# A change to a kernel

A Trainium2 kernel in Tile for eight cores. Each change is traced through the code before it is run; then its result is given, and at the end why.

## The inputs

From the reference program:

~~~python
kernel_name = 'mk_xattn_ffn_d1_seqx_r8_871bef'
~~~

The reference program's inputs, by name, type and shape, before any split over the cores:

~~~text
x: bfloat16 [1, 1024, 128]
ctx_768: bfloat16 [1, 6404, 96]
L0_xattn_Wq: bfloat16 [128, 512]
L0_xattn_Wk: bfloat16 [96, 512]
L0_xattn_Wv: bfloat16 [96, 512]
L0_xattn_Wo: bfloat16 [512, 128]
L0_xattn_bo: bfloat16 [128]
L0_ffn_wf: bfloat16 [128, 128]
L0_ffn_uf: bfloat16 [128, 128]
L0_ffn_bf: bfloat16 [128]
L0_ffn_wi: bfloat16 [128, 128]
L0_ffn_ui: bfloat16 [128, 128]
L0_ffn_bi: bfloat16 [128]
L0_ffn_wc: bfloat16 [128, 128]
L0_ffn_uc: bfloat16 [128, 128]
L0_ffn_bc: bfloat16 [128]
L0_ffn_wo: bfloat16 [128, 128]
L0_ffn_uo: bfloat16 [128, 128]
L0_ffn_bo: bfloat16 [128]
L0_ffn_in_c: bfloat16 [128]
~~~

## The kernel

This version passes the check below.

~~~python
import concourse.bass as bass
from concourse import mybir
FP = mybir.dt.float32
BF = mybir.dt.bfloat16
ACT = mybir.ActivationFunctionType
ALU = mybir.AluOpType
H, DH, C, CK, NQ = 8, 64, 128, 96, 128
NKV = 6404
NT = 50
NL = NKV - NT * 128
EPS = 1e-5
PET = 8
def input_shard_spec():
    return {"x": (None, ("core_a", "core_b", "hbm"), None)}
def kernel(tc, ins, outs):
    nc = tc.nc
    out = outs[0]
    ctx = ins["ctx_768"][0]
    E = mybir.EngineType
    with tc.sbuf_pool(name="const", bufs=1) as cp, tc.sbuf_pool(name="work", bufs=1) as wp, \
         tc.sbuf_pool(name="pt", bufs=5) as ptp, \
         tc.manual_schedule(engines={E.PE, E.Activation, E.DVE, E.Pool, E.SP}):
        x_sb = cp.tile([128, C], BF, name="x_sb")
        wq_sb = cp.tile([C, 512], BF, name="wq_sb")
        wk_sb = cp.tile([CK, 512], BF, name="wk_sb")
        wv_sb = cp.tile([CK, 512], BF, name="wv_sb")
        wo_sb = cp.tile([128, 4, C], BF, name="wo_sb")
        ctxv = cp.tile([128, NT, CK + 1], BF, name="ctxv")
        lw = cp.tile([128, 8, 128], BF, name="lw")
        rows = cp.tile([128, 5, 128], BF, name="rows")
        c0b = cp.tile([128, 1], BF, name="c0b")
        ctxl = cp.tile([64, CK + 1], BF, name="ctxl")
        lT = cp.tile([CK, NL], BF, name="lT")
        ident = cp.tile([128, 128], BF, name="ident")
        mhalf = cp.tile([128, 1], FP, name="mhalf")
        ones = cp.tile([128, 128], BF, name="ones")
        fill = cp.tile([128, 512], BF, name="fill")
        ctxT = cp.tile([CK, NT, 128], BF, name="ctxT")
        ctx_r = ctx[0:NT * 128, :].rearrange("(p t) d -> p t d", t=NT)
        def load_ctx(eng, a, b):
            eng.dma_start(out=ctxv[:, a:b, 0:CK], in_=ctx_r[:, a:b, :])
        nc.sync.dma_start(out=wq_sb[:], in_=ins["L0_xattn_Wq"][:, :])
        nc.scalar.dma_start(out=x_sb[:], in_=ins["x"][0])
        nc.sync.dma_start(out=wk_sb[:], in_=ins["L0_xattn_Wk"][:, :])
        nc.vector.memset(fill[:], 0.0)
        nc.vector.memset(mhalf[:], -0.5)
        nc.vector.memset(ctxv[:, :, CK:CK + 1], 1.0)
        nc.vector.memset(ones[:], 1.0)
        nc.vector.memset(ctxl[:], 0.0)
        nc.gpsimd.memset(ident[:], 0.0)
        nc.gpsimd.affine_select(out=ident[:], in_=ident[:], pattern=[[-1, 128]], compare_op=ALU.not_equal,
                                fill=1.0, base=0, channel_multiplier=1)
        for a, b in [(0, 4), (4, 8)]:
            load_ctx(nc.sync, a, b)
        nc.sync.dma_start(out=wv_sb[:], in_=ins["L0_xattn_Wv"][:, :])
        nc.sync.dma_start(out=wo_sb[:], in_=ins["L0_xattn_Wo"][:, :].rearrange("(b p) c -> p b c", p=128))
        for a, b in [(8, 16), (16, 32), (32, 50)]:
            load_ctx(nc.sync, a, b)
        warm = wp.tile([128, 1], FP, name="warm")
        nc.scalar.activation(out=warm[:], in_=mhalf[:], func=ACT.Exp)
        def ln_stats(src, tag):
            st = wp.tile([128, 6], FP, name="st" + tag)
            mv = wp.tile([128, 2], FP, name="mv" + tag)
            rs = wp.tile([128, 1], FP, name="rs" + tag)
            nc.vector.bn_stats(out=st[:], in_=src)
            nc.vector.bn_aggr(out=mv[:], in_=st[:])
            ve = wp.tile([128, 1], FP, name="ve" + tag)
            nc.vector.tensor_scalar_add(ve[:], mv[:, 1:2], EPS)
            nc.gpsimd.tensor_tensor(out=rs[:], in0=ve[:], in1=mhalf[:], op=ALU.pow)
            return mv, rs
        def ln_apply(dst, src, mv, rs):
            nc.vector.tensor_scalar(out=dst, in0=src, scalar1=mv[:, 0:1], scalar2=rs[:],
                                    op0=ALU.subtract, op1=ALU.mult)
        wqT = [cp.tile([128, 2, C], BF, name="wqT%d" % i) for i in range(2)]
        wkT = cp.tile([128, 4, CK], BF, name="wkT")
        A = [cp.tile([C, 4, CK], BF, name="A%d" % r) for r in range(2)]
        qT = [cp.tile([CK, 512], BF, name="qT%d" % r) for r in range(2)]
        pre = tc.psum_pool(name="pre", bufs=1)
        pp = pre.__enter__()
        pct = [pp.tile([128, 1024], BF, name="pct%d" % i) for i in range(2)]
        pwq = [pp.tile([128, 1024], BF, name="pwq%d" % i) for i in range(2)]
        pxd = pp.tile([128, 512], FP, name="pxd")
        pwk = pp.tile([128, 8, 128], BF, name="pwk")
        pq = [pp.tile([128, 512], FP, name="pq%d" % i) for i in range(2)]
        pa = [pwq[r][:].bitcast(FP) for r in range(2)]
        def spin(n, w=128):
            for _ in range(n):
                nc.tensor.matmul(pxd[:, 0:w], lhsT=fill[:, 0:128], rhs=fill[:, 0:w], start=True, stop=True)
        spin(4, 512)
        spin(1)
        for i in range(2):
            for b in range(2):
                nc.tensor.transpose(pwq[i][:, b * C:(b + 1) * C], wq_sb[:, (2 * i + b) * 128:(2 * i + b + 1) * 128], ident[:])
            nc.scalar.copy(wqT[i][:].rearrange("p b c -> p (b c)"), pwq[i][:, 0:2 * C])
        spin(1)
        for b in range(4):
            nc.tensor.transpose(pwk[:, b, 0:CK], wk_sb[:, b * 128:(b + 1) * 128], ident[0:CK, 0:CK])
        spin(5)
        mv1, rs1 = ln_stats(x_sb[:], "1")
        xn = wp.tile([128, C], BF, name="xn")
        xnT = wp.tile([128, 128], BF, name="xnT")
        nc.vector.tensor_scalar_mul(wkT[:], pwk[:, 0:4, 0:CK], DH ** -0.5)
        for b in range(4):
            for r in range(2):
                nc.tensor.matmul(pa[r][:, b * CK:(b + 1) * CK], lhsT=wqT[b // 2][64 * r:64 * r + 64, b % 2, :],
                                 rhs=wkT[64 * r:64 * r + 64, b, :], start=True, stop=True)
        ln_apply(xn[:], x_sb[:], mv1, rs1)
        pxn = pq[1][:].bitcast(BF)[:, 0:128]
        nc.tensor.transpose(pxn, xn[:], ident[:])
        nc.scalar.copy(A[0][:].rearrange("p b d -> p (b d)"), pa[0][:, 0:4 * CK])
        nc.vector.tensor_copy(xnT[:], pxn)
        nc.vector.tensor_copy(A[1][:].rearrange("p b d -> p (b d)"), pa[1][:, 0:4 * CK])
        for t in range(2):
            nc.tensor.transpose(pct[1][0:CK, t * 128:(t + 1) * 128], ctxv[:, t, 0:CK], ident[:])
        nc.scalar.copy(ctxT[:, 0:2, :].rearrange("p t k -> p (t k)"), pct[1][0:CK, 0:256])
        spin(2)
        for r in range(2):
            for b in range(4):
                nc.tensor.matmul(pq[r][0:CK, b * NQ:(b + 1) * NQ], lhsT=A[r][:, b, :], rhs=xnT[:], start=True, stop=True)
            if r == 0:
                nc.scalar.copy(qT[0][:], pq[0][0:CK, :])
                for t in range(2, PET):
                    nc.tensor.transpose(pct[0][0:CK, (t - 2) * 128:(t - 1) * 128], ctxv[:, t, 0:CK], ident[:])
            else:
                nc.vector.tensor_copy(qT[1][:], pq[1][0:CK, :])
        nc.vector.tensor_copy(ctxT[:, 2:PET, :].rearrange("p t k -> p (t k)"), pct[0][0:CK, 0:128 * (PET - 2)])
        p0 = [ptp.tile([128, 512], BF, name="p0%d" % r, bufs=1) for r in range(2)]
        for r in range(2):
            nc.tensor.matmul(pq[r][:], lhsT=ctxT[:, 0, :], rhs=qT[r][:], start=True, stop=True)
            nc.scalar.activation(out=p0[r][:], in_=pq[r][:], func=ACT.Exp)
        pre.__exit__(None, None, None)
        for i, n in enumerate(("wf", "wi", "wc", "wo", "uf", "ui", "uc", "uo")):
            nc.sync.dma_start(out=lw[:, i, :], in_=ins["L0_ffn_" + n][:, :])
        nc.gpsimd.memset(rows[:], 0.0)
        for i, n in enumerate(("L0_ffn_bf", "L0_ffn_bi", "L0_ffn_bc", "L0_ffn_bo", "L0_xattn_bo")):
            nc.sync.dma_start(out=rows[0:1, i, :], in_=ins[n][:].unsqueeze(0))
        nc.sync.dma_start(out=c0b[:], in_=ins["L0_ffn_in_c"][:].unsqueeze(1))
        for g in range(2):
            for j in range(4):
                p0l = 32 * g + 16 * g + NL * j
                nc.sync.dma_start(out=ctxl[p0l:p0l + NL, 0:CK], in_=ctx[NT * 128:NKV, :])
        with nc.allow_non_contiguous_dma(reason="4 keys"):
            nc.sync.dma_start(out=lT[:], in_=ctx[NT * 128:NKV, :].rearrange("k d -> d k"))
        mask = cp.tile([64, 4], BF, name="mask")
        ctxlv = cp.tile([64, 4, CK + 1], BF, name="ctxlv")
        nc.gpsimd.memset(mask[:], 1.0)
        nc.gpsimd.memset(ctxl[:, CK:CK + 1], 1.0)
        for g in range(2):
            nc.gpsimd.affine_select(out=mask[32 * g:32 * g + 32, :], in_=mask[32 * g:32 * g + 32, :], pattern=[[-NL, 4]],
                                    compare_op=ALU.is_ge, fill=0.0, base=-16 * g, channel_multiplier=1)
            nc.gpsimd.affine_select(out=mask[32 * g:32 * g + 32, :], in_=mask[32 * g:32 * g + 32, :], pattern=[[NL, 4]],
                                    compare_op=ALU.is_ge, fill=0.0, base=NL - 1 + 16 * g, channel_multiplier=-1)
        nc.gpsimd.tensor_tensor(out=ctxlv[:], in0=ctxl[:].unsqueeze(1).to_broadcast([64, 4, CK + 1]),
                                in1=mask[:].unsqueeze(2).to_broadcast([64, 4, CK + 1]), op=ALU.mult)
        wvT = cp.tile([128, 4, CK], BF, name="wvT")
        W = cp.tile([CK, H, C], BF, name="W")
        accx = tc.psum_pool(name="acc", bufs=1, reuse_waits="tile")
        sx = tc.psum_pool(name="ps", bufs=3, reuse_waits="tile")
        accp = accx.__enter__()
        for i in range(2):
            accp.tile([128, 512], FP, name="hold%d" % i, tag="acc%d" % i)
        psp = sx.__enter__()
        def fold_a():
            for i in range(3):
                for j in range(4):
                    nc.vector.transpose(wvT[32 * j:32 * j + 32, :, 32 * i:32 * i + 32],
                                        wv_sb[32 * i:32 * i + 32, :].rearrange("p (b m) -> p b m", b=4)[:, :, 32 * j:32 * j + 32])
        def fold_b():
            pw2 = psp.tile([CK, 2, 4, C], FP, name="pw2", tag="s")
            for b in range(4):
                for r in range(2):
                    nc.tensor.matmul(pw2[:, r, b, :], lhsT=wvT[64 * r:64 * r + 64, b, :],
                                     rhs=wo_sb[64 * r:64 * r + 64, b, :], start=True, stop=True)
            nc.vector.tensor_copy(W[:, 0:4, :], pw2[:, 0])
            nc.vector.tensor_copy(W[:, 4:8, :], pw2[:, 1])
        def scores(t, split=False):
            s = psp.tile([128, H * NQ], FP, name="s", tag="s")
            if t == NT:
                for j in range(H):
                    nc.tensor.matmul(s[:, NL * j:NL * j + NL], lhsT=qT[j // 4][:, (j % 4) * NQ:(j % 4 + 1) * NQ], rhs=lT[:],
                                     start=True, stop=True)
                plq = ptp.tile([128, 32], BF, name="plq", bufs=1)
                p = ptp.tile([64, NQ], BF, name="pl", bufs=1)
                nc.scalar.activation(out=plq[:], in_=s[:, 0:NL * H], func=ACT.Exp)
                for i in range(4):
                    for g in range(2):
                        nc.vector.transpose(p[32 * g:32 * g + 32, 32 * i:32 * i + 32], plq[32 * i:32 * i + 32, :])
                return p
            for r in range(2):
                nc.tensor.matmul(s[:, r * 512:r * 512 + 512], lhsT=ctxT[:, t, :], rhs=qT[r][:], start=True, stop=True)
            if split:
                p2 = [ptp.tile([128, 512], BF, name="p2%d" % r, bufs=1) for r in range(2)]
                for r in range(2):
                    nc.scalar.activation(out=p2[r][:], in_=s[:, r * 512:r * 512 + 512], func=ACT.Exp)
                return lambda j: p2[j // 4][:, (j % 4) * NQ:(j % 4 + 1) * NQ]
            p = ptp.tile([128, H * NQ], BF, name="p", tag="p")
            nc.scalar.activation(out=p[:], in_=s[:], func=ACT.Exp)
            return lambda j: p[:, j * NQ:(j + 1) * NQ]
        acc = []
        def av(t, p, first, last):
            if first:
                acc.extend(accp.tile([128, 4, CK + 1], FP, name="acc%d" % i, tag="acc%d" % i) for i in range(2))
            if t == NT:
                for g in range(2):
                    nc.tensor.matmul(acc[g][:], lhsT=p[32 * g:32 * g + 32, :], rhs=ctxlv[32 * g:32 * g + 32],
                                     start=False, stop=False, skip_group_check=True)
                return
            for j in range(H):
                nc.tensor.matmul(acc[j // 4][:, j % 4, :], lhsT=p(j), rhs=ctxv[:, t, :],
                                 start=(first and j % 4 == 0), stop=last, skip_group_check=True)
        lwT = cp.tile([128, 8, 128], BF, name="lwT")
        c0 = cp.tile([128, 1], FP, name="c0")
        c0B = cp.tile([128, 128], BF, name="c0B")
        def dve_ctx(a, b):
            for i in range(4):
                for j in range(3):
                    nc.vector.transpose(ctxT[32 * j:32 * j + 32, a:b, 32 * i:32 * i + 32],
                                        ctxv[32 * i:32 * i + 32, a:b, 32 * j:32 * j + 32])
        def dve_weights():
            for i in range(4):
                for j in range(4):
                    nc.vector.transpose(lwT[32 * j:32 * j + 32, :, 32 * i:32 * i + 32],
                                        lw[32 * i:32 * i + 32, :, 32 * j:32 * j + 32])
            for a, b in ((0, 2), (4, 6), (7, 8)):
                nc.vector.tensor_scalar_mul(lwT[:, a:b, :], lwT[:, a:b, :], 0.5)
            nc.vector.tensor_scalar_mul(rows[0:1, 0:2, :], rows[0:1, 0:2, :], 0.5)
            nc.vector.tensor_copy(c0[:], c0b[:])
            nc.vector.tensor_copy(c0B[:], c0b[:].to_broadcast([128, 128]))
        order = list(range(45)) + [NT] + list(range(45, NT))
        LA = 3
        ps = {0: lambda j: p0[j // 4][:, (j % 4) * NQ:(j % 4 + 1) * NQ]}
        jobs = {0: lambda: dve_ctx(8, 11), 1: lambda: dve_ctx(11, 14), 2: lambda: dve_ctx(14, 20),
                3: lambda: dve_ctx(20, 26), 13: fold_a, 14: lambda: dve_ctx(26, 32), 22: fold_b,
                23: lambda: dve_ctx(32, 38), 24: lambda: dve_ctx(38, 44), 25: lambda: dve_ctx(44, 50), 26: dve_weights}
        N = len(order)
        for k in range(N):
            if k > 0:
                ps[k] = scores(order[k], split=(k == N - 1))
            if k in jobs:
                jobs[k]()
            if k >= LA:
                av(order[k - LA], ps.pop(k - LA), k == LA, False)
        ta = psp.tile([128, 2, 512], FP, name="ta", tag="s")
        pr = ta[:, 0, 0:C]
        pg = ta[:, 1, 0:384].rearrange("p (i q) -> p i q", i=3)
        for k in range(N - LA, N):
            av(order[k], ps.pop(k), False, k == N - 1)
        nc.tensor.matmul(pr, lhsT=ident[:], rhs=x_sb[:], start=True, stop=False)
        nc.tensor.matmul(pr, lhsT=ones[:], rhs=rows[:, 4, :], start=False, stop=False)
        tb = psp.tile([128, 2, 512], FP, name="tb", tag="s")
        tcc = psp.tile([128, 2, 512], FP, name="tcc", tag="s")
        pg1 = tcc[:, 1, 0:128]
        po = [tb[:, 0, 0:128].bitcast(BF), tcc[:, 0, 0:128].bitcast(BF)]
        for i in range(3):
            nc.tensor.matmul(pg[:, i, :], lhsT=lwT[:, 4 + i, :], rhs=c0B[:], start=(i == 0), stop=False,
                             skip_group_check=True)
            nc.tensor.matmul(pg[:, i, :], lhsT=rows[:, i, :], rhs=ones[:], start=False, stop=False,
                             skip_group_check=True)
        nc.tensor.matmul(pg1, lhsT=ones[:], rhs=rows[:, 3, :], start=True, stop=False)
        rec = [wp.tile([128, 4], FP, name="rec%d" % i) for i in range(2)]
        oh = [wp.tile([128, 2, CK], BF, name="oh%d" % i) for i in range(4)]
        ohT = [wp.tile([CK, 2, 128], BF, name="ohT%d" % i) for i in range(2)] + [wp.tile([CK, 4, 128], BF, name="ohT2")]
        ohTv = [ohT[0][:], ohT[1][:], ohT[2][:, 0:2, :], ohT[2][:, 2:4, :]]
        def norm(i):
            j = (2 * i) % 4
            nc.vector.tensor_tensor(out=oh[i][:], in0=acc[i // 2][:, j:j + 2, 0:CK],
                                    in1=rec[i // 2][:, j:j + 2].unsqueeze(2).to_broadcast([128, 2, CK]), op=ALU.mult)
        def flip(i):
            for b in range(2):
                nc.tensor.transpose(po[i][0:CK, b * 128:(b + 1) * 128], oh[i][:, b, :], ident[:])
        def proj(i):
            for b in range(2):
                nc.tensor.matmul(pr, lhsT=ohTv[i][:, b, :], rhs=W[:, 2 * i + b, :], start=False, stop=(i == 3 and b == 1))
        nc.vector.reciprocal(rec[0][:], acc[0][:, :, CK])
        norm(0)
        nc.vector.reciprocal(rec[1][:], acc[1][:, :, CK])
        norm(1)
        norm(2)
        norm(3)
        td = accp.tile([128, 1024], BF, name="td", tag="acc0")
        dm = accp.tile([128, 512], FP, name="dm", tag="acc1")
        po += [td[:, 0:256], td[:, 256:512]]
        def stir(n, w=512):
            for _ in range(n):
                nc.tensor.matmul(dm[:, 0:w], lhsT=fill[:, 0:128], rhs=fill[:, 0:w], start=True, stop=True)
        flip(0)
        flip(1)
        nc.scalar.copy(ohT[0][:].rearrange("p b q -> p (b q)"), po[0][0:CK, 0:256])
        nc.scalar.copy(ohT[1][:].rearrange("p b q -> p (b q)"), po[1][0:CK, 0:256])
        flip(2)
        flip(3)
        nc.vector.tensor_copy(ohT[2][:].rearrange("p b q -> p (b q)"), td[0:CK, 0:512])
        proj(0)
        proj(1)
        proj(2)
        proj(3)
        stir(6)
        mv2, rs2 = ln_stats(pr, "2")
        xc = wp.tile([128, C], BF, name="xc")
        x2n = wp.tile([128, C], BF, name="x2n")
        nc.vector.tensor_scalar(out=xc[:], in0=pr, scalar1=mv2[:, 0:1], scalar2=None, op0=ALU.subtract)
        nc.vector.tensor_scalar(out=x2n[:], in0=xc[:], scalar1=rs2[:], scalar2=None, op0=ALU.mult)
        p6 = td[:, 512:640]
        nc.tensor.transpose(p6, x2n[:], ident[:])
        x2T = wp.tile([128, 128], BF, name="x2T")
        nc.vector.tensor_copy(x2T[:], p6)
        stir(1, 256)
        for i in range(3):
            nc.tensor.matmul(pg[:, i, :], lhsT=lwT[:, i, :], rhs=x2T[:], start=False, stop=True, skip_group_check=True)
        nc.tensor.matmul(pg1, lhsT=x2T[:], rhs=lwT[:, 3, :], start=False, stop=False)
        stir(2)
        gf = wp.tile([128, 128], FP, name="gf")
        gi = wp.tile([128, 2, 128], FP, name="gi")
        nc.scalar.activation(out=gi[:], in_=pg[:, 1:3, :], func=ACT.Tanh)
        nc.scalar.activation(out=gf[:], in_=pg[:, 0, :], func=ACT.Tanh)
        ig = wp.tile([128, 128], BF, name="ig")
        fc = wp.tile([128, 128], BF, name="fc")
        nc.vector.scalar_tensor_tensor(out=ig[:], in0=gi[:, 0, :], scalar=1.0, in1=gi[:, 1, :], op0=ALU.add, op1=ALU.mult)
        nc.vector.tensor_scalar(out=fc[:], in0=gf[:], scalar1=1.0, scalar2=c0[:], op0=ALU.add, op1=ALU.mult)
        nc.tensor.matmul(pg1, lhsT=ig[:], rhs=lwT[:, 7, :], start=False, stop=False)
        nc.tensor.matmul(pg1, lhsT=fc[:], rhs=lwT[:, 7, :], start=False, stop=True)
        ht = wp.tile([128, 128], FP, name="ht")
        nc.scalar.activation(out=ht[:], in_=pg1, func=ACT.Tanh)
        y = wp.tile([128, 128], BF, name="y")
        nc.vector.tensor_add(y[:], ht[:], pr)
        sx.__exit__(None, None, None)
        accx.__exit__(None, None, None)
        every = wp.tile([128, 8, C], BF, name="every")
        with tc.collective(replica_groups=[list(range(8))], shared_outs=[every[:]], sems=1) as cc:
            (recv,) = cc.sems
            cc.remote_dma_broadcast_einops(every[:], y[:], remote_sem=recv, repeat="R (a j) f -> S (R a) j f", sizes={"j": 8})
            cc.wait_inc(recv, 16, acquire=[every[:]])
        nc.sync.dma_start(out=out[0].rearrange("(p j) f -> p j f", j=8), in_=every[:])
~~~

## The check

Each version is built for the chip and then run in the instruction-level simulator with its race detector on. The run must end, and the outputs must be finite and agree with the reference within bounds. A version can fail by a data race, a semaphore race, a deadlock, NaN or inf, wrong values, a read of memory that it has not written, or a refusal by the build. The simulator fills memory that was never written with NaN and refuses most reads of bytes that still belong to an earlier tile. Tile gives a tile its slot at its first write; tiles of one tag take their slots in the order in which the code first writes them, while other ready work may be reordered; a deadlock over slots is found when the kernel is built.

## Change 1, to the kernel above

~~~diff
--- before.py
+++ after.py
@@ -9,6 +9,7 @@
 NT = 50
 NL = NKV - NT * 128
 EPS = 1e-5
+L_MIN, L_MAX = 1e-25, 1e30
 PET = 8
 def input_shard_spec():
     return {"x": (None, ("core_a", "core_b", "hbm"), None)}
@@ -58,7 +59,7 @@
             load_ctx(nc.sync, a, b)
         warm = wp.tile([128, 1], FP, name="warm")
         nc.scalar.activation(out=warm[:], in_=mhalf[:], func=ACT.Exp)
-        def ln_stats(src, tag):
+        def ln_stats(src, tag, pool=True):
             st = wp.tile([128, 6], FP, name="st" + tag)
             mv = wp.tile([128, 2], FP, name="mv" + tag)
             rs = wp.tile([128, 1], FP, name="rs" + tag)
@@ -66,7 +67,11 @@
             nc.vector.bn_aggr(out=mv[:], in_=st[:])
             ve = wp.tile([128, 1], FP, name="ve" + tag)
             nc.vector.tensor_scalar_add(ve[:], mv[:, 1:2], EPS)
-            nc.gpsimd.tensor_tensor(out=rs[:], in0=ve[:], in1=mhalf[:], op=ALU.pow)
+            if pool:
+                nc.gpsimd.tensor_tensor(out=rs[:], in0=ve[:], in1=mhalf[:], op=ALU.pow)
+            else:
+                nc.scalar.sqrt(rs[:], ve[:])
+                nc.vector.reciprocal(rs[:], rs[:])
             return mv, rs
         def ln_apply(dst, src, mv, rs):
             nc.vector.tensor_scalar(out=dst, in0=src, scalar1=mv[:, 0:1], scalar2=rs[:],
@@ -197,8 +202,8 @@
             nc.scalar.activation(out=p[:], in_=s[:], func=ACT.Exp)
             return lambda j: p[:, j * NQ:(j + 1) * NQ]
         acc = []
-        def av(t, p, first, last):
-            if first:
+        def av(t, p, first, last, again=False):
+            if first and not again:
                 acc.extend(accp.tile([128, 4, CK + 1], FP, name="acc%d" % i, tag="acc%d" % i) for i in range(2))
             if t == NT:
                 for g in range(2):
@@ -240,89 +245,160 @@
                 jobs[k]()
             if k >= LA:
                 av(order[k - LA], ps.pop(k - LA), k == LA, False)
+        y = wp.tile([128, 128], BF, name="y")
+        ok = wp.tile([128, H], BF, name="ok")
+        good = wp.tile([1, 1], mybir.dt.int32, name="good")
+        def finish(ta, tag, fast):
+            pr = ta[:, 0, 0:C]
+            pg = ta[:, 1, 0:384].rearrange("p (i q) -> p i q", i=3)
+            nc.tensor.matmul(pr, lhsT=ident[:], rhs=x_sb[:], start=True, stop=False)
+            nc.tensor.matmul(pr, lhsT=ones[:], rhs=rows[:, 4, :], start=False, stop=False)
+            tb = psp.tile([128, 2, 512], FP, name="tb" + tag, tag="s")
+            tcc = psp.tile([128, 2, 512], FP, name="tcc" + tag, tag="s")
+            pg1 = tcc[:, 1, 0:128]
+            po = [tb[:, 0, 0:128].bitcast(BF), tcc[:, 0, 0:128].bitcast(BF)]
+            for i in range(3):
+                nc.tensor.matmul(pg[:, i, :], lhsT=lwT[:, 4 + i, :], rhs=c0B[:], start=(i == 0), stop=False,
+                                 skip_group_check=True)
+                nc.tensor.matmul(pg[:, i, :], lhsT=rows[:, i, :], rhs=ones[:], start=False, stop=False,
+                                 skip_group_check=True)
+            nc.tensor.matmul(pg1, lhsT=ones[:], rhs=rows[:, 3, :], start=True, stop=False)
+            rec8 = wp.tile([128, H], FP, name="rec8" + tag)
+            rec = [rec8[:, 0:4], rec8[:, 4:8]]
+            oh = [wp.tile([128, 2, CK], BF, name="oh%d" % i + tag) for i in range(4)]
+            ohT = [wp.tile([CK, 2, 128], BF, name="ohT%d" % i + tag) for i in range(2)] + [wp.tile([CK, 4, 128], BF, name="ohT2" + tag)]
+            ohTv = [ohT[0][:], ohT[1][:], ohT[2][:, 0:2, :], ohT[2][:, 2:4, :]]
+            def norm(i):
+                j = (2 * i) % 4
+                nc.vector.tensor_tensor(out=oh[i][:], in0=acc[i // 2][:, j:j + 2, 0:CK],
+                                        in1=rec[i // 2][:, j:j + 2].unsqueeze(2).to_broadcast([128, 2, CK]), op=ALU.mult)
+            def flip(i):
+                for b in range(2):
+                    nc.tensor.transpose(po[i][0:CK, b * 128:(b + 1) * 128], oh[i][:, b, :], ident[:])
+            def proj(i):
+                for b in range(2):
+                    nc.tensor.matmul(pr, lhsT=ohTv[i][:, b, :], rhs=W[:, 2 * i + b, :], start=False, stop=(i == 3 and b == 1))
+            nc.vector.reciprocal(rec[0], acc[0][:, :, CK])
+            norm(0)
+            nc.vector.reciprocal(rec[1], acc[1][:, :, CK])
+            norm(1)
+            norm(2)
+            norm(3)
+            td = accp.tile([128, 1024], BF, name="td" + tag, tag="acc0")
+            dm = accp.tile([128, 512], FP, name="dm" + tag, tag="acc1")
+            po += [td[:, 0:256], td[:, 256:512]]
+            def stir(n, w=512):
+                for _ in range(n if fast else 0):
+                    nc.tensor.matmul(dm[:, 0:w], lhsT=fill[:, 0:128], rhs=fill[:, 0:w], start=True, stop=True)
+            flip(0)
+            flip(1)
+            nc.scalar.copy(ohT[0][:].rearrange("p b q -> p (b q)"), po[0][0:CK, 0:256])
+            nc.scalar.copy(ohT[1][:].rearrange("p b q -> p (b q)"), po[1][0:CK, 0:256])
+            flip(2)
+            flip(3)
+            nc.vector.tensor_copy(ohT[2][:].rearrange("p b q -> p (b q)"), td[0:CK, 0:512])
+            if fast:
+                nc.vector.tensor_scalar(out=ok[:], in0=rec8[:], scalar1=1.0 / L_MAX, scalar2=None, op0=ALU.is_ge)
+                nc.vector.scalar_tensor_tensor(out=ok[:], in0=rec8[:], scalar=1.0 / L_MIN, in1=ok[:], op0=ALU.is_le, op1=ALU.mult)
+            proj(0)
+            proj(1)
+            proj(2)
+            proj(3)
+            if fast:
+                nc.tensor.matmul(dm[0:1, 0:H], lhsT=ones[:, 0:1], rhs=ok[:], start=True, stop=True)
+            stir(6)
+            mv2, rs2 = ln_stats(pr, "2" + tag, fast)
+            xc = wp.tile([128, C], BF, name="xc" + tag)
+            x2n = wp.tile([128, C], BF, name="x2n" + tag)
+            nc.vector.tensor_scalar(out=xc[:], in0=pr, scalar1=mv2[:, 0:1], scalar2=None, op0=ALU.subtract)
+            nc.vector.tensor_scalar(out=x2n[:], in0=xc[:], scalar1=rs2[:], scalar2=None, op0=ALU.mult)
+            if fast:
+                nc.vector.tensor_reduce(out=good[:], in_=dm[0:1, 0:H], axis=mybir.AxisListType.X, op=ALU.add)
+            p6 = td[:, 512:640]
+            nc.tensor.transpose(p6, x2n[:], ident[:])
+            x2T = wp.tile([128, 128], BF, name="x2T" + tag)
+            nc.vector.tensor_copy(x2T[:], p6)
+            stir(1, 256)
+            for i in range(3):
+                nc.tensor.matmul(pg[:, i, :], lhsT=lwT[:, i, :], rhs=x2T[:], start=False, stop=True, skip_group_check=True)
+            nc.tensor.matmul(pg1, lhsT=x2T[:], rhs=lwT[:, 3, :], start=False, stop=False)
+            stir(2)
+            gf = wp.tile([128, 128], FP, name="gf" + tag)
+            gi = wp.tile([128, 2, 128], FP, name="gi" + tag)
+            nc.scalar.activation(out=gi[:], in_=pg[:, 1:3, :], func=ACT.Tanh)
+            nc.scalar.activation(out=gf[:], in_=pg[:, 0, :], func=ACT.Tanh)
+            ig = wp.tile([128, 128], BF, name="ig" + tag)
+            fc = wp.tile([128, 128], BF, name="fc" + tag)
+            nc.vector.scalar_tensor_tensor(out=ig[:], in0=gi[:, 0, :], scalar=1.0, in1=gi[:, 1, :], op0=ALU.add, op1=ALU.mult)
+            nc.vector.tensor_scalar(out=fc[:], in0=gf[:], scalar1=1.0, scalar2=c0[:], op0=ALU.add, op1=ALU.mult)
+            nc.tensor.matmul(pg1, lhsT=ig[:], rhs=lwT[:, 7, :], start=False, stop=False)
+            nc.tensor.matmul(pg1, lhsT=fc[:], rhs=lwT[:, 7, :], start=False, stop=True)
+            ht = wp.tile([128, 128], FP, name="ht" + tag)
+            nc.scalar.activation(out=ht[:], in_=pg1, func=ACT.Tanh)
+            nc.vector.tensor_add(y[:], ht[:], pr)
         ta = psp.tile([128, 2, 512], FP, name="ta", tag="s")
-        pr = ta[:, 0, 0:C]
-        pg = ta[:, 1, 0:384].rearrange("p (i q) -> p i q", i=3)
         for k in range(N - LA, N):
             av(order[k], ps.pop(k), False, k == N - 1)
-        nc.tensor.matmul(pr, lhsT=ident[:], rhs=x_sb[:], start=True, stop=False)
-        nc.tensor.matmul(pr, lhsT=ones[:], rhs=rows[:, 4, :], start=False, stop=False)
-        tb = psp.tile([128, 2, 512], FP, name="tb", tag="s")
-        tcc = psp.tile([128, 2, 512], FP, name="tcc", tag="s")
-        pg1 = tcc[:, 1, 0:128]
-        po = [tb[:, 0, 0:128].bitcast(BF), tcc[:, 0, 0:128].bitcast(BF)]
-        for i in range(3):
-            nc.tensor.matmul(pg[:, i, :], lhsT=lwT[:, 4 + i, :], rhs=c0B[:], start=(i == 0), stop=False,
-                             skip_group_check=True)
-            nc.tensor.matmul(pg[:, i, :], lhsT=rows[:, i, :], rhs=ones[:], start=False, stop=False,
-                             skip_group_check=True)
-        nc.tensor.matmul(pg1, lhsT=ones[:], rhs=rows[:, 3, :], start=True, stop=False)
-        rec = [wp.tile([128, 4], FP, name="rec%d" % i) for i in range(2)]
-        oh = [wp.tile([128, 2, CK], BF, name="oh%d" % i) for i in range(4)]
-        ohT = [wp.tile([CK, 2, 128], BF, name="ohT%d" % i) for i in range(2)] + [wp.tile([CK, 4, 128], BF, name="ohT2")]
-        ohTv = [ohT[0][:], ohT[1][:], ohT[2][:, 0:2, :], ohT[2][:, 2:4, :]]
-        def norm(i):
-            j = (2 * i) % 4
-            nc.vector.tensor_tensor(out=oh[i][:], in0=acc[i // 2][:, j:j + 2, 0:CK],
-                                    in1=rec[i // 2][:, j:j + 2].unsqueeze(2).to_broadcast([128, 2, CK]), op=ALU.mult)
-        def flip(i):
-            for b in range(2):
-                nc.tensor.transpose(po[i][0:CK, b * 128:(b + 1) * 128], oh[i][:, b, :], ident[:])
-        def proj(i):
-            for b in range(2):
-                nc.tensor.matmul(pr, lhsT=ohTv[i][:, b, :], rhs=W[:, 2 * i + b, :], start=False, stop=(i == 3 and b == 1))
-        nc.vector.reciprocal(rec[0][:], acc[0][:, :, CK])
-        norm(0)
-        nc.vector.reciprocal(rec[1][:], acc[1][:, :, CK])
-        norm(1)
-        norm(2)
-        norm(3)
-        td = accp.tile([128, 1024], BF, name="td", tag="acc0")
-        dm = accp.tile([128, 512], FP, name="dm", tag="acc1")
-        po += [td[:, 0:256], td[:, 256:512]]
-        def stir(n, w=512):
-            for _ in range(n):
-                nc.tensor.matmul(dm[:, 0:w], lhsT=fill[:, 0:128], rhs=fill[:, 0:w], start=True, stop=True)
-        flip(0)
-        flip(1)
-        nc.scalar.copy(ohT[0][:].rearrange("p b q -> p (b q)"), po[0][0:CK, 0:256])
-        nc.scalar.copy(ohT[1][:].rearrange("p b q -> p (b q)"), po[1][0:CK, 0:256])
-        flip(2)
-        flip(3)
-        nc.vector.tensor_copy(ohT[2][:].rearrange("p b q -> p (b q)"), td[0:CK, 0:512])
-        proj(0)
-        proj(1)
-        proj(2)
-        proj(3)
-        stir(6)
-        mv2, rs2 = ln_stats(pr, "2")
-        xc = wp.tile([128, C], BF, name="xc")
-        x2n = wp.tile([128, C], BF, name="x2n")
-        nc.vector.tensor_scalar(out=xc[:], in0=pr, scalar1=mv2[:, 0:1], scalar2=None, op0=ALU.subtract)
-        nc.vector.tensor_scalar(out=x2n[:], in0=xc[:], scalar1=rs2[:], scalar2=None, op0=ALU.mult)
-        p6 = td[:, 512:640]
-        nc.tensor.transpose(p6, x2n[:], ident[:])
-        x2T = wp.tile([128, 128], BF, name="x2T")
-        nc.vector.tensor_copy(x2T[:], p6)
-        stir(1, 256)
-        for i in range(3):
-            nc.tensor.matmul(pg[:, i, :], lhsT=lwT[:, i, :], rhs=x2T[:], start=False, stop=True, skip_group_check=True)
-        nc.tensor.matmul(pg1, lhsT=x2T[:], rhs=lwT[:, 3, :], start=False, stop=False)
-        stir(2)
-        gf = wp.tile([128, 128], FP, name="gf")
-        gi = wp.tile([128, 2, 128], FP, name="gi")
-        nc.scalar.activation(out=gi[:], in_=pg[:, 1:3, :], func=ACT.Tanh)
-        nc.scalar.activation(out=gf[:], in_=pg[:, 0, :], func=ACT.Tanh)
-        ig = wp.tile([128, 128], BF, name="ig")
-        fc = wp.tile([128, 128], BF, name="fc")
-        nc.vector.scalar_tensor_tensor(out=ig[:], in0=gi[:, 0, :], scalar=1.0, in1=gi[:, 1, :], op0=ALU.add, op1=ALU.mult)
-        nc.vector.tensor_scalar(out=fc[:], in0=gf[:], scalar1=1.0, scalar2=c0[:], op0=ALU.add, op1=ALU.mult)
-        nc.tensor.matmul(pg1, lhsT=ig[:], rhs=lwT[:, 7, :], start=False, stop=False)
-        nc.tensor.matmul(pg1, lhsT=fc[:], rhs=lwT[:, 7, :], start=False, stop=True)
-        ht = wp.tile([128, 128], FP, name="ht")
-        nc.scalar.activation(out=ht[:], in_=pg1, func=ACT.Tanh)
-        y = wp.tile([128, 128], BF, name="y")
-        nc.vector.tensor_add(y[:], ht[:], pr)
+        finish(ta, "", True)
+        n_good = nc.values_load(good[0:1, 0:1], min_val=0, max_val=NQ * H)
+        with tc.If(n_good < NQ * H):
+            GT = 8
+            groups = [(a, min(a + GT, NT)) for a in range(0, NT, GT)]
+            mx = wp.tile([128, H, len(groups)], FP, name="mx")
+            mneg = wp.tile([128, H], FP, name="mneg")
+            mhi = wp.tile([128, H], BF, name="mhi")
+            mhf = wp.tile([128, H], FP, name="mhf")
+            mlo = wp.tile([128, H], FP, name="mlo")
+            dneg = [[wp.tile([128, 4, NQ], BF, name="dneg%d%d" % (i, r)) for r in range(2)] for i in range(2)]
+            for j in range(H):
+                qj = qT[j // 4][:, (j % 4) * NQ:(j % 4 + 1) * NQ]
+                for g, (a, b) in enumerate(groups):
+                    s = psp.tile([128, GT * 128], FP, name="sm", tag="s")
+                    n = (b - a) * 128
+                    for u in range(a, b, 4):
+                        v = min(u + 4, b)
+                        nc.tensor.matmul(s[:, (u - a) * 128:(v - a) * 128], lhsT=qj,
+                                         rhs=ctxT[:, u:v, :].rearrange("p t k -> p (t k)"), start=True, stop=True)
+                    if b == NT:
+                        nc.tensor.matmul(s[:, n:n + NL], lhsT=qj, rhs=lT[:], start=True, stop=True)
+                        n += NL
+                    nc.vector.tensor_reduce(out=mx[:, j, g:g + 1], in_=s[:, 0:n], axis=mybir.AxisListType.X, op=ALU.max)
+            nc.vector.tensor_reduce(out=mneg[:], in_=mx[:], axis=mybir.AxisListType.X, op=ALU.max)
+            nc.vector.tensor_scalar_mul(mneg[:], mneg[:], -1.0)
+            nc.vector.tensor_copy(mhi[:], mneg[:])
+            nc.vector.tensor_copy(mhf[:], mhi[:])
+            nc.vector.tensor_sub(mlo[:], mneg[:], mhf[:])
+            for j in range(H):
+                for i, m in enumerate((mhf, mlo)):
+                    nc.vector.tensor_scalar(out=dneg[i][j // 4][:, j % 4, :], in0=ident[:], scalar1=m[:, j:j + 1], scalar2=None,
+                                            op0=ALU.mult)
+            acc[:] = [accp.tile([128, 4, CK + 1], FP, name="bcc%d" % i, tag="acc%d" % i) for i in range(2)]
+            for k, t in enumerate(order):
+                s = psp.tile([128, H * NQ], FP, name="sx", tag="s")
+                if t == NT:
+                    plq = ptp.tile([128, 32], BF, name="plqx", bufs=1)
+                    pl = ptp.tile([64, NQ], BF, name="plx", bufs=1)
+                    for j in range(H):
+                        nc.tensor.matmul(s[:, NL * j:NL * j + NL], lhsT=qT[j // 4][:, (j % 4) * NQ:(j % 4 + 1) * NQ], rhs=lT[:],
+                                         start=True, stop=True)
+                    for j in range(H):
+                        nc.scalar.activation(out=plq[:, NL * j:NL * j + NL], in_=s[:, NL * j:NL * j + NL], func=ACT.Exp,
+                                             bias=mneg[:, j:j + 1])
+                    for i in range(4):
+                        for g in range(2):
+                            nc.vector.transpose(pl[32 * g:32 * g + 32, 32 * i:32 * i + 32], plq[32 * i:32 * i + 32, :])
+                    av(t, pl, False, False)
+                    continue
+                for r in range(2):
+                    sr = s[:, r * 512:r * 512 + 512]
+                    nc.tensor.matmul(sr, lhsT=ctxT[:, t, :], rhs=qT[r][:], start=True, stop=False)
+                    for i in range(2):
+                        nc.tensor.matmul(sr, lhsT=ones[:], rhs=dneg[i][r][:].rearrange("p j q -> p (j q)"), start=False, stop=(i == 1))
+                p = ptp.tile([128, H * NQ], BF, name="px", tag="p")
+                nc.scalar.activation(out=p[:], in_=s[:], func=ACT.Exp)
+                av(t, lambda j: p[:, j * NQ:(j + 1) * NQ], k == 0, k == N - 1, True)
+            tax = psp.tile([128, 2, 512], FP, name="tax", tag="s")
+            finish(tax, "x", False)
         sx.__exit__(None, None, None)
         accx.__exit__(None, None, None)
         every = wp.tile([128, 8, C], BF, name="every")
~~~

### Trace

1. The diff by hunk.
   - Constants `L_MIN, L_MAX` are added.
   - `ln_stats` gains `pool`; its false arm runs `nc.scalar.sqrt` then `nc.vector.reciprocal` on `rs`.
   - `av` gains `again`, which skips the `accp.tile` call.
   - The tail becomes `finish(ta, tag, fast)`. New SBUF tiles are `ok`, `good` (int32) and `rec8`, and `y` moves up. New uses of `dm` (tag acc1) are a matmul into `dm[0:1, 0:H]` and a reduce of it.
   - `values_load(good)` and a `tc.If` follow. The block takes a row maximum (tiles `sm`, tag s), builds `dneg`, repeats attention (`sx`, `px`, `bcc0/1`), and calls `finish(tax, "x", False)`.

2. `ok` and the bounds. `rec8` is written in halves by the two reciprocals, both before `is_ge`. 1/L_MAX = 1e-30 and 1/L_MIN = 1e25 are normal fp32 numbers. `ok` holds 0 or 1, exact in bf16, and the in-place second instruction has equal shapes [128, 8]. The operands are legal for VectorE.

3. The count. `matmul(dm[0:1, 0:H], lhsT=ones[:, 0:1], rhs=ok[:], start=True, stop=True)` has K=128, M=1, N=8, so each column receives up to 128, and 8 columns sum to 1024 = NQ*H. Does that value survive until the reduce? Next comes `stir(6)`, with `fast` true: six matmuls into `dm[:, 0:512]` with `start=True` and `fill` operands. `fill` was memset to 0.0. They overwrite columns 0 to 7 of row 0 with zeros. The Trainium skill's PSUM page says a first_mm matmul overwrites and that matmul writes land in issue order. The reduce `tensor_reduce(out=good[:], in_=dm[0:1, 0:H], ...)` comes after `stir(6)` and before `stir(1, 256)`. It therefore reads zeros, and `good` = 0 on every run.

4. Consequence: `n_good < NQ * H` is 0 < 1024, always true. The value lies within min_val 0 and max_val 1024. The block always executes and overwrites `y`. This wastes time but makes no wrong number by itself; correctness rests on the block. Access order on `dm` is matmul, stir, reduce, stir: every cross-engine pair has a RAW or WAR dependency that Tile orders.

5. `good` as int32. The reduce adds eight fp32 values and writes a 4-byte integer; no narrow output takes part. Whether the builder objects to an integer sum is not shown by a printed line. `ok` and `mhi` are bf16 but come from elementwise instructions.

6. Slots entering the block. Pool ps has 3 slots of 4096 bytes, two banks each; acc has two banks; total 8. `ta`, `tb`, `tcc` hold all three ps slots until their last readers: `y` add (`ta`), tanh of `pg1` (`tcc`), the ohT copy (`tb`). All lie before the If. Could the first `sm` tile wait on something later? No: those readers are earlier in program order.

7. The maximum pass. groups = (0,8), (8,16), ..., (48,50): 7 groups, matching `mx` [128, 8, 7].
   - j=0, g=0: u=0 writes columns 0:512, u=4 writes 512:1024, one bank each, n=1024.
   - Middle j=4, g=3: a=24, b=32, the same shape, with qj from `qT[1]` columns 0:128.
   - Last g=6: u=48, v=50 writes 0:256; then the lT matmul writes 256:260, n=260.
   The second start in that bank clears bits, not data, as the skill's PSUM page states, so the first 256 scores remain for the reduce. Only 0:260 is read, all of it written. `ctxT` 0:8 was filled in the preamble, 8:50 by the jobs; `lT` came by DMA.

8. `mneg` is the reduced maximum, negated. `mhi` bf16, `mhf` back to fp32, `mlo` the residue. All 56 columns of `mx` are written before the final reduce. `dneg[i][r]` is four diagonal blocks, `ident` times the scalar column; j=0..7 fills both r and all four blocks. ones.T times diag(m) puts m[q] in every key row, which matches scores laid out [key, q]. Per bank the group is start, no start, no start with stop: scores + hi + lo. The rounding of `mlo` to bf16 is negligible.

9. Second attention. k=0, t=0: `px` from exp of at most about 1; `av(..., True, False, True)` skips allocation and starts at j%4==0, so the other three heads find their bits clear and overwrite. k=45, t=50: eight 4-column activations with a per-q bias write all 32 columns of `plqx` before the transposes; `mneg` has q on partitions, as `s` does there. `ctxlv` rows are unchanged. k=50, t=49: `last` true. The lambda's `p` is called at once, so late binding does no harm. `acc[:] =` replaces the list in place, so `av` and `norm` see `bcc`.

10. acc tags. `bcc0` needs `td` free: its last read is the `x2T` copy. `bcc1` needs `dm` free: the last accesses are the reduce and `stir(2)`. Then `tdx` waits for the norms of `bcc0`. `dmx` is never written, as stir runs zero times and the ok matmul is fast only; by the slot rule it takes no slot. Names in the block carry suffixes, and `plqx`, `plx` are new names with one buffer each.

11. Second finish. First writes in tag s go tax, tccx, tbx; three slots, the last `sx` tiles freed by their exps. `poX` uses bank 0 of tb and tcc, `pg1` bank 1 of tcc. `rows`, `lwT`, `c0B`, `W` and `x_sb` are only read after `dve_weights` and fold_b, so nothing is scaled twice. `rs` gets 1/sqrt(ve): ve ≥ 1e-5, so no NaN. Sqrt, between Exp and Tanh, switches tables, and the skill's ScalarE page says the compiler back end loads the table each activation needs.

12. Space: the block adds about 12 KiB (`dneg` 4 KiB, oh and ohT 3.5 KiB among it) to a modest total; no limit is near. No gpsimd instruction touches PSUM. The final broadcast reads `y`, whose last writer is the add inside the block, ordered by Tile.

13. Weighing. The count is wiped by `stir(6)`, so the guard always reports failure, but the repeated path gives the same function with a subtracted maximum. The riskiest new access is the read of `good` into registers and the always-taken branch; value 0 is within range and the block has complete writes. Remaining doubt lies in the builder's view of the integer reduce and of the If. A pass is forecast, on the slow path.

Verdict before the run: it passes the check (chance of passing: 74 in 100).

### Result

The version was refused by the build.

~~~text
ValueError: Not accumulating in float32! This might be a precision bug. Fix or silence `with nc.allow_low_precision(reason=...):`
~~~

## Trying a fix

The message refuses an accumulation whose result is not float32; it prints no line or tile. The only printed sum of that kind is `tensor_reduce(out=good[:], in_=dm[0:1, 0:H], ..., op=ALU.add)`: `good` is int32, and change 1 added both. The other reduces use `ALU.max` into the FP tiles `mx` and `mneg`. A repair can sum in FP and convert afterwards, because `values_load` here reads the integer. A count of at most 1024 is exact in both types, so an FP tile and a `tensor_copy` supply it. The same count has a second fault, found in step 3: `stir(6)` zeroes it before the reduce, so the guard never reports success. The count's matmul therefore has to follow `stir(6)`; the reduce already comes before `stir(1, 256)`.

~~~diff
--- before.py
+++ after.py
@@ -249,4 +249,5 @@
         ok = wp.tile([128, H], BF, name="ok")
         good = wp.tile([1, 1], mybir.dt.int32, name="good")
+        goodf = wp.tile([1, 1], FP, name="goodf")
         def finish(ta, tag, fast):
             pr = ta[:, 0, 0:C]
@@ -305,7 +306,7 @@
             proj(2)
             proj(3)
+            stir(6)
             if fast:
                 nc.tensor.matmul(dm[0:1, 0:H], lhsT=ones[:, 0:1], rhs=ok[:], start=True, stop=True)
-            stir(6)
             mv2, rs2 = ln_stats(pr, "2" + tag, fast)
             xc = wp.tile([128, C], BF, name="xc" + tag)
@@ -314,5 +315,6 @@
             nc.vector.tensor_scalar(out=x2n[:], in0=xc[:], scalar1=rs2[:], scalar2=None, op0=ALU.mult)
             if fast:
-                nc.vector.tensor_reduce(out=good[:], in_=dm[0:1, 0:H], axis=mybir.AxisListType.X, op=ALU.add)
+                nc.vector.tensor_reduce(out=goodf[:], in_=dm[0:1, 0:H], axis=mybir.AxisListType.X, op=ALU.add)
+                nc.vector.tensor_copy(good[:], goodf[:])
             p6 = td[:, 512:640]
             nc.tensor.transpose(p6, x2n[:], ident[:])
~~~

The sum now ends in float32 and the copy turns an exact count into int32. With ordinary sums of exponentials the count should be 1024, so the block is skipped. The new tile is 4 bytes per partition in SBUF, and `dm` keeps its bank. The remaining risk is what the refusal hid: the build never reached `values_load`, the `tc.If` block and its slots. That leaves a pass likely but not certain. Chance of passing: 77 in 100.

The patched version passed the check.

The run confirms that the build accepts the float32 sum and its int32 copy, and that the outputs agree; the patched version was not run on a chip. The patch cures the refused reduction and gives up nothing but one added `tensor_copy`. The moved count matmul was not tested alone: no run prints `good` or shows which way `tc.If` went, so the repeated attention may not have been executed.

## Why change 1 failed

The deciding rule comes from the builder's message: a `tensor_reduce` with `op=ALU.add` has to end in float32 unless `nc.allow_low_precision` is opened around it. Neither an fp32 source in PSUM nor the exactness of a small count lifts it. Before the change the kernel had no `tensor_reduce` at all, and its matmuls summed into FP tiles or FP views of PSUM.

The second fault rests on the rule that a matmul with `start=True` overwrites what it covers, in issue order. By the code no check would object to it, because the block would recompute `y`.

On a chip. The build refuses this version, so no program exists and nothing reaches a chip.

The trace in hindsight. Step 5 went wrong. It reached the right instruction and the int32 output, then left it with "Whether the builder objects to an integer sum is not shown by a printed line". The step weighed the 4-byte write width, which is a different rule, and the int32 output of an `op=ALU.add` deserved more weight because a refusal by the build counts as a failure. Step 13 repeated the doubt and still forecast a pass.

Step 3's finding holds on the printed lines: with the change as first written, the slow branch would always be taken. The patched version puts the count after `stir(6)`, so by the code 1024 reaches the guard when every entry of `ok` is 1.

To carry over. When a change adds a `tensor_reduce` with `ALU.add`, check the dtype of its output tile: the builder refuses such a reduce into a tile that is not float32 outside `nc.allow_low_precision`, even where an int32 count would be exact.
